# A change to a kernel

A Trainium2 kernel in Tile for eight cores. Each change is traced through the code before it is run; then its result is given, and at the end why.

## The reference

~~~python
import numpy as np
import jax
import jax.numpy as jnp
def _softmax(x, axis=-1):
    return jax.nn.softmax(x, axis=axis)
def _gelu(x):
    return jax.nn.gelu(x, approximate=True)
def _silu(x):
    return jax.nn.silu(x)
def _sigmoid(x):
    return jax.nn.sigmoid(x)
def _layernorm(x, axis=-1, eps=1e-05):
    m = jnp.mean(x, axis=axis, keepdims=True)
    v = jnp.var(x, axis=axis, keepdims=True)
    return (x - m) / jnp.sqrt(v + eps)
def _scatter_add(tgt, idx, src, axis=0):
    return tgt.at[idx].add(src)
def _segment_sum(src, seg, n):
    return jax.ops.segment_sum(src, seg, n)
kernel_name = 'mk_seq_postln_d1_jaxref_r8_e421c1'
def setup_float32(seed: int=0):
    np.random.seed(seed)
    _w = jnp.asarray
    def _L0_attn_setup():
        import jax, jax.numpy as jnp
        import numpy as np
        NEG_INF = -1e+30
        def rotary_pos_emb(x):
            B, T, H, D = x.shape
            exponents = (jnp.arange(0, D, 2)[:D // 2] // D).astype(jnp.float32)
            freqs = 1.0 / jnp.power(jnp.float32(1000.0), exponents)
            theta = jnp.arange(T, dtype=jnp.float32)[:, None] * freqs[None, :]
            cos = jnp.cos(theta)[None, :, None, :]
            sin = jnp.sin(theta)[None, :, None, :]
            xr = x.astype(jnp.float32).reshape(B, T, H, D // 2, 2)
            x0, x1 = (xr[..., 0], xr[..., 1])
            out = jnp.stack([x0 * cos - x1 * sin, x0 * sin + x1 * cos], axis=-1)
            return out.reshape(B, T, H, D).astype(x.dtype)
        def attention_fwd(x, wq, wk, wv, wo, n_heads=32):
            B, T, C = x.shape
            hd = C // n_heads
            xq = (x @ wq.T).reshape(B, T, n_heads, hd)
            xk = (x @ wk.T).reshape(B, T, n_heads, hd)
            xv = (x @ wv.T).reshape(B, T, n_heads, hd)
            xq = rotary_pos_emb(xq)
            xk = rotary_pos_emb(xk)
            scale = hd ** (-0.5)
            scores = jnp.einsum('bqhd,bkhd->bhqk', xq, xk) * scale
            causal = jnp.tril(jnp.ones((T, T), dtype=bool))
            scores = jnp.where(causal[None, None], scores, NEG_INF)
            probs = jax.nn.softmax(scores.astype(jnp.float32), axis=-1).astype(xq.dtype)
            out = jnp.einsum('bhqk,bkhd->bqhd', probs, xv).reshape(B, T, C)
            return out @ wo.T
        key = jax.random.key(0)
        ks = jax.random.split(key, 5)
        B, T, C = (2, 256, 512)
        s = 0.02
        return {'x': jax.random.normal(ks[0], (B, T, C), jnp.float32), 'wq': jax.random.normal(ks[1], (C, C), jnp.float32) * s, 'wk': jax.random.normal(ks[2], (C, C), jnp.float32) * s, 'wv': jax.random.normal(ks[3], (C, C), jnp.float32) * s, 'wo': jax.random.normal(ks[4], (C, C), jnp.float32) * s}
    _L0_attn_in = _L0_attn_setup()
    def _L0_ffn_setup():
        import jax, jax.numpy as jnp
        import numpy as np
        HIDDEN = 512
        INTER = 1376
        def _ternary_quantize(w):
            scale = jnp.mean(jnp.abs(w))
            return jnp.clip(jnp.round(w / scale), -1.0, 1.0) * scale
        key = jax.random.key(0)
        kx, kg, ku, kd = jax.random.split(key, 4)
        x = jax.random.normal(kx, (2, 256, HIDDEN), dtype=jnp.float32)
        w_gate = _ternary_quantize(jax.random.normal(kg, (INTER, HIDDEN), dtype=jnp.float32) * 0.02)
        w_up = _ternary_quantize(jax.random.normal(ku, (INTER, HIDDEN), dtype=jnp.float32) * 0.02)
        w_down = _ternary_quantize(jax.random.normal(kd, (HIDDEN, INTER), dtype=jnp.float32) * 0.02)
        return {'x': x, 'w_gate': w_gate, 'w_up': w_up, 'w_down': w_down}
    _L0_ffn_in = _L0_ffn_setup()
    _d = {'L0_attn_x': _L0_attn_in['x'], 'L0_attn_wq': _L0_attn_in['wq'], 'L0_attn_wk': _L0_attn_in['wk'], 'L0_attn_wv': _L0_attn_in['wv'], 'L0_attn_wo': _L0_attn_in['wo'], 'L0_ffn_w_gate': _L0_ffn_in['w_gate'], 'L0_ffn_w_up': _L0_ffn_in['w_up'], 'L0_ffn_w_down': _L0_ffn_in['w_down']}
    _x0 = _d['L0_attn_x']
    _d['L0_attn_x'] = jax.random.normal(jax.random.fold_in(jax.random.key(0), 1), (4, 256, 512), dtype=_x0.dtype)
    del _x0
    return _d
def reference_float32(L0_attn_x, L0_attn_wq, L0_attn_wk, L0_attn_wv, L0_attn_wo, L0_ffn_w_gate, L0_ffn_w_up, L0_ffn_w_down):
    def _L0_attn_ref(x, wq, wk, wv, wo):
        import jax, jax.numpy as jnp
        import numpy as np
        NEG_INF = -1e+30
        def rotary_pos_emb(x):
            B, T, H, D = x.shape
            exponents = (jnp.arange(0, D, 2)[:D // 2] // D).astype(jnp.float32)
            freqs = 1.0 / jnp.power(jnp.float32(1000.0), exponents)
            theta = jnp.arange(T, dtype=jnp.float32)[:, None] * freqs[None, :]
            cos = jnp.cos(theta)[None, :, None, :]
            sin = jnp.sin(theta)[None, :, None, :]
            xr = x.astype(jnp.float32).reshape(B, T, H, D // 2, 2)
            x0, x1 = (xr[..., 0], xr[..., 1])
            out = jnp.stack([x0 * cos - x1 * sin, x0 * sin + x1 * cos], axis=-1)
            return out.reshape(B, T, H, D).astype(x.dtype)
        def attention_fwd(x, wq, wk, wv, wo, n_heads=32):
            B, T, C = x.shape
            hd = C // n_heads
            xq = (x @ wq.T).reshape(B, T, n_heads, hd)
            xk = (x @ wk.T).reshape(B, T, n_heads, hd)
            xv = (x @ wv.T).reshape(B, T, n_heads, hd)
            xq = rotary_pos_emb(xq)
            xk = rotary_pos_emb(xk)
            scale = hd ** (-0.5)
            scores = jnp.einsum('bqhd,bkhd->bhqk', xq, xk) * scale
            causal = jnp.tril(jnp.ones((T, T), dtype=bool))
            scores = jnp.where(causal[None, None], scores, NEG_INF)
            probs = jax.nn.softmax(scores.astype(jnp.float32), axis=-1).astype(xq.dtype)
            out = jnp.einsum('bhqk,bkhd->bqhd', probs, xv).reshape(B, T, C)
            return out @ wo.T
        return attention_fwd(x, wq, wk, wv, wo)
    def _L0_ffn_ref(x, w_gate, w_up, w_down):
        import jax, jax.numpy as jnp
        import numpy as np
        HIDDEN = 512
        INTER = 1376
        def _ternary_quantize(w):
            scale = jnp.mean(jnp.abs(w))
            return jnp.clip(jnp.round(w / scale), -1.0, 1.0) * scale
        xf = x.astype(jnp.float32) / 128.0
        gate = jnp.einsum('bsh,ih->bsi', xf, w_gate)
        up = jnp.einsum('bsh,ih->bsi', xf, w_up)
        inter = jax.nn.silu(gate) * up
        inter_q = jnp.trunc(jnp.clip(inter * 128.0, -128.0, 127.0)).astype(jnp.int8)
        down = jnp.einsum('bsi,hi->bsh', inter_q.astype(jnp.float32), w_down)
        out = jnp.trunc(jnp.clip(down * 128.0, -128.0, 127.0)).astype(jnp.int8)
        return out
    x = L0_attn_x
    x = _layernorm(x + _L0_attn_ref(x, L0_attn_wq, L0_attn_wk, L0_attn_wv, L0_attn_wo), axis=-1)
    x = _layernorm(x + _L0_ffn_ref(x, L0_ffn_w_gate, L0_ffn_w_up, L0_ffn_w_down), axis=-1)
    return x
_drawn_inputs = setup_float32
def setup_float32(seed=0):
    import zlib
    import numpy as np
    out = dict(_drawn_inputs(seed))
    spreads = {}
    factors = {'L0_attn_wq': 8.0, 'L0_attn_wk': 7.902}
    for name, (base, spread) in spreads.items():
        noise = np.random.default_rng([zlib.crc32(name.encode()), seed]).standard_normal(out[name].shape)
        drawn = base * np.exp(spread * noise) if base else spread * noise
        out[name] = jnp.asarray(drawn.astype(out[name].dtype))
    for name, factor in factors.items():
        out[name] = (out[name] * factor).astype(out[name].dtype)
    return out
def setup_inputs():
    return {k: jnp.asarray(v).astype(jnp.bfloat16) for k, v in setup_float32(0).items()}
def reference(**inputs):
    out = reference_float32(**{k: v.astype(jnp.float32) for k, v in inputs.items()})
    return jax.tree.map(lambda v: v.astype(jnp.bfloat16), out)
~~~

## The kernel

This version passes the check below.

~~~python
import numpy as np
import ml_dtypes
from concourse import mybir
import concourse.bass as bass
BF = mybir.dt.bfloat16
F32 = mybir.dt.float32
I8 = mybir.dt.int8
ALU = mybir.AluOpType
ACTF = mybir.ActivationFunctionType
AX = mybir.AxisListType
BIG = -30000.0
CUT = 0.5 - 2.0 ** -17
EPS = 1e-5
INTER = 1376
NBLK = 11
def input_shard_spec():
    return {"L0_attn_x": (("core_a", "core_b"), None, None)}
def _tables():
    t = np.arange(256)
    cs = np.stack([np.cos(t.astype(np.float64)), np.sin(t.astype(np.float64))])
    ktab = np.broadcast_to(cs.reshape(1, 512), (128, 512))
    rows = [np.r_[0:64, 192:256], np.r_[64:128, 128:192]]
    f32_dyn = np.concatenate([np.broadcast_to(0.25 * cs[:, r].reshape(1, 256), (128, 256)) for r in rows], axis=0)
    bf_dyn = []
    for r in rows:
        mask = np.where(np.arange(256)[None, :] <= r[:, None], 0.0, BIG)
        cap = np.empty((128, 128))
        k = np.arange(128)[:, None]
        cap[:, :64] = np.where(k <= r[None, :64], 0.0, BIG)
        cap[:, 64:] = np.where(k + 128 <= r[None, 64:], 0.0, BIG)
        bf_dyn.append(np.concatenate([mask, cap.T], axis=1))
    bf_dyn = np.concatenate(bf_dyn, axis=0)
    eye = np.eye(128)
    R = np.zeros((128, 128))
    for i in range(0, 128, 2):
        R[i, i + 1] = 1
        R[i + 1, i] = -1
    folds = []
    for p in range(2):
        keep = ((np.arange(128) // 16) % 2 == p).astype(float)[None, :]
        for a, b in ((eye, R), (-R, eye)):
            folds += [a * keep, b * keep]
    sel, ssum = np.zeros((2, 128, 128)), np.zeros((2, 128, 128))
    for p in range(2):
        for r in range(4):
            for d in range(16):
                sel[p, 32 * r + d, 32 * r + 16 * p + d] = 1
                ssum[p, 32 * r + 16, 32 * r + 16 * p + d] = 1
    bf_st = np.concatenate([eye, eye[:, 64:]] + folds + [sel[0], sel[1], ssum[0], ssum[1]], axis=1)
    c = lambda a, d: np.ascontiguousarray(a.astype(d))
    return (c(ktab, np.float32), c(f32_dyn, np.float32),
            c(bf_dyn, ml_dtypes.bfloat16), c(bf_st, ml_dtypes.bfloat16))
def kernel(tc, ins, outs):
    nc = tc.nc
    out = outs[0]
    x = ins["L0_attn_x"]
    ktab_n, qtab_n, bfd_n, bfs_n = _tables()
    ktab_d = nc.inline_tensor(ktab_n, name="ktab")
    qtab_d = nc.inline_tensor(qtab_n, name="qtab")
    bfd_d = nc.inline_tensor(bfd_n, name="bfdyn")
    bfs_d = nc.inline_tensor(bfs_n, name="bfst")
    with tc.sbuf_pool(name="sb", bufs=1) as sb, tc.psum_pool(name="ps", bufs=1) as ps:
        half = nc.gpsimd.partition_id() % 2
        bfs = sb.tile([128, 1728], BF, name="bfs")
        ktab = sb.tile([128, 512], F32, name="ktab")
        qtab = sb.tile([128, 256], F32, name="qtab")
        bfd = sb.tile([128, 384], BF, name="bfd")
        xq = sb.tile([128, 512], BF, name="xq")
        xT = sb.tile([128, 4, 256], BF, name="xT")
        wkT = sb.tile([128, 4, 512], BF, name="wkT")
        wqT = sb.tile([128, 4, 512], BF, name="wqT")
        wvT = sb.tile([128, 4, 512], BF, name="wvT")
        woT = sb.tile([128, 4, 512], BF, name="woT")
        wgT = sb.tile([128, 4, INTER], BF, name="wgT")
        wuT = sb.tile([128, 4, INTER], BF, name="wuT")
        wdT = sb.tile([128, NBLK, 512], BF, name="wdT")
        nc.sync.dma_start_transpose(out=xT[:], in_=x[0])
        nc.sync.dma_start_transpose(out=wkT[:], in_=ins["L0_attn_wk"][:, :])
        nc.sync.dma_start_transpose(out=wqT[:], in_=ins["L0_attn_wq"][:, :])
        nc.sync.dma_start_transpose(out=wvT[:], in_=ins["L0_attn_wv"][:, :])
        nc.sync.dma_start_transpose(out=woT[:], in_=ins["L0_attn_wo"][:, :])
        nc.sync.dma_start_transpose(out=wgT[:], in_=ins["L0_ffn_w_gate"][:, :])
        nc.sync.dma_start_transpose(out=wuT[:], in_=ins["L0_ffn_w_up"][:, :])
        wd = ins["L0_ffn_w_down"]
        nc.sync.dma_start_transpose(out=wdT[:, 0:10, :], in_=wd[:, 0:1280])
        nc.sync.dma_start_transpose(out=wdT[:, 10:11, :], in_=wd[:, INTER - 128:INTER])
        nc.scalar.dma_start(out=bfs[:], in_=bfs_d[:, :])
        nc.scalar.dma_start(out=ktab[:], in_=ktab_d[:, :])
        nc.gpsimd.dma_start(out=xq[0:64, :], in_=x[0, bass.ds(half * 64, 64), :])
        nc.gpsimd.dma_start(out=xq[64:128, :], in_=x[0, bass.ds(192 - half * 64, 64), :])
        nc.gpsimd.dma_start(out=qtab[:], in_=qtab_d[bass.ds(half * 128, 128), :])
        nc.gpsimd.dma_start(out=bfd[:], in_=bfd_d[bass.ds(half * 128, 128), :])
        eye, eyeX = bfs[:, 0:128], bfs[:, 0:192]
        fold = [bfs[:, 192 + 128 * i:320 + 128 * i] for i in range(8)]
        sel = [bfs[:, 1216 + 128 * i:1344 + 128 * i] for i in range(2)]
        ssum = [bfs[:, 1472 + 128 * i:1600 + 128 * i] for i in range(2)]
        mask, cap = bfd[:, 0:256], bfd[:, 256:384]
        vS = sb.tile([128, 2, 32, 32], BF, name="vS")
        nc.gpsimd.memset(vS[:, :, :, 16:32], 1.0)
        mhalf = sb.tile([128, 1], F32, name="mhalf")
        nc.gpsimd.memset(mhalf[:], -0.5)
        S = ps.tile([128, 4, 512], F32, name="S")
        T = ps.tile([128, 4, 512], F32, name="T")
        MM = nc.tensor.matmul
        xqT = sb.tile([128, 4, 128], BF, name="xqT")
        xqp = T[:, 3, 0:256].bitcast(BF)
        for k in range(4):
            nc.tensor.transpose(xqp[:, 128 * k:128 * k + 128], xq[:, 128 * k:128 * k + 128], eye)
        nc.scalar.copy(xqT[:].rearrange("p a b -> p (a b)"), xqp)
        kS = sb.tile([128, 4, 2, 256], BF, name="kS")
        q4 = sb.tile([128, 2, 512], BF, name="q4")
        qS = sb.tile([128, 4, 512], BF, name="qS")
        negm = sb.tile([128, 4, 2, 4], BF, name="negm")
        P = sb.tile([128, 32, 192], BF, name="P")
        aP = sb.tile([128, 8, 128], BF, name="aP")
        pq = S[:, 0, :]
        for t in range(4):
            for k in range(4):
                MM(pq[:, 128 * t:128 * t + 128], wqT[:, k, 128 * t:128 * t + 128], xqT[:, k, :],
                   start=(k == 0), stop=(k == 3))
        for i in range(2):
            nc.vector.tensor_mul(q4[:, i, :].rearrange("p (t q) -> p t q", t=4),
                                 pq.rearrange("p (t q) -> p t q", t=4),
                                 qtab[:, 128 * i:128 * i + 128].unsqueeze(1).broadcast_to([128, 4, 128]))
        for i in range(4):
            MM(T[:, i, :], fold[2 * i], q4[:, 0, :], start=True, stop=False)
            MM(T[:, i, :], fold[2 * i + 1], q4[:, 1, :], start=False, stop=True)
            nc.scalar.copy(qS[:, i, :], T[:, i, :])
        def qop(t, p, i, r, c0, c1):
            return qS[32 * r:32 * r + 32, 2 * p + i, 128 * t + c0:128 * t + c1]
        def kop(t, i, r, c0, c1):
            return kS[32 * r:32 * r + 32, t, i, c0:c1]
        for t in range(4):
            pk = T[:, t % 2, 0:256]
            for k in range(4):
                MM(pk, wkT[:, k, 128 * t:128 * t + 128], xT[:, k, :], start=(k == 0), stop=(k == 3))
            nc.vector.tensor_mul(kS[:, t, :, :], pk.unsqueeze(1).broadcast_to([128, 2, 256]),
                                 ktab[:].rearrange("p (a b) -> p a b", a=2))
            for p in range(2):
                o = 256 * p
                for j in range(4):
                    MM(S[:, j, o:o + 256], eye, mask, start=True, stop=False)
                for i in range(2):
                    for j in range(4):
                        MM(S[:, j, o:o + 256], qop(t, p, i, j, 0, 128), kop(t, i, j, 0, 256),
                           start=False, stop=(i == 1))
                nc.vector.tensor_reduce(negm[:, t, p, :], S[:, :, o:o + 256], axis=AX.X,
                                        op=ALU.max, negate=True)
        for b in range(2):
            pv = T[:, 2 + b, :]
            for k in range(4):
                MM(pv, xT[:, k, 128 * b:128 * b + 128], wvT[:, k, :], start=(k == 0), stop=(k == 3))
            nc.scalar.copy(vS[:, b, :, 0:16], pv.rearrange("p (h d) -> p h d", d=16))
        for g in range(8):
            t, p = g // 2, g % 2
            o = 192 * (g % 2)
            for j in range(4):
                MM(T[:, j, o:o + 192], negm[:, t, p, j:j + 1].to_broadcast([128, 128]), eyeX, start=True, stop=False)
            for j in range(4):
                MM(T[:, j, o:o + 256].rearrange("p (a b) -> p a b", a=2)[:, :, 0:64], cap, eye, start=False, stop=False)
            for i in range(2):
                for j in range(4):
                    MM(T[:, j, o:o + 128], kop(t, i, j, 0, 128), qop(t, p, i, j, 0, 128), start=False, stop=False)
                for j in range(4):
                    MM(T[:, j, o + 128:o + 192], kop(t, i, j, 128, 256), qop(t, p, i, j, 64, 128), start=False, stop=(i == 1))
            Pg = P[:, 4 * g:4 * g + 4, :]
            nc.scalar.activation(Pg, T[:, :, o:o + 192], ACTF.Exp)
            pa = T[:, g % 4, 384:512]
            for j in range(4):
                h = 8 * t + 2 * j + p
                r = slice(32 * j, 32 * j + 32)
                MM(pa[r, :], vS[:, 0, h, :], P[:, 4 * g + j, 0:128], start=True, stop=False)
                MM(pa[r, 64:128], vS[:, 1, h, :], P[:, 4 * g + j, 128:192], start=False, stop=True)
            nc.scalar.copy(aP[:, g, :], pa)
        num = S[:, 0, :].rearrange("p (a b) -> p a b", a=4)
        den = S[:, 1, :].rearrange("p (a b) -> p a b", a=4)
        for p in range(2):
            MM(num, sel[p], aP[:, p::2, :], start=(p == 0), stop=(p == 1))
            MM(den, ssum[p], aP[:, p::2, :], start=(p == 0), stop=(p == 1))
        rden = sb.tile([128, 4, 128], F32, name="rden")
        aT = sb.tile([128, 4, 128], BF, name="aT")
        nc.vector.reciprocal(rden[:], den)
        nc.vector.tensor_mul(aT[:], num, rden[:])
        po = S[:, 2, :]
        for k in range(4):
            MM(po, aT[:, k, :], woT[:, k, :], start=(k == 0), stop=(k == 3))
        def layernorm(y, dsts, nm):
            st = sb.tile([128, 6], F32, name=nm + "st")
            mv = sb.tile([128, 2], F32, name=nm + "mv")
            ve = sb.tile([128, 1], F32, name=nm + "ve")
            rs = sb.tile([128, 1], F32, name=nm + "rs")
            nc.vector.bn_stats(st[:], y)
            nc.vector.bn_aggr(mv[:], st[:])
            nc.gpsimd.tensor_scalar(ve[:], mv[:, 1:2], EPS, None, ALU.add)
            nc.gpsimd.tensor_tensor(rs[:], ve[:], mhalf[:], ALU.pow)
            for d in dsts:
                nc.vector.tensor_scalar(d, y, mv[:, 0:1], rs[:], ALU.subtract, ALU.mult)
        y1 = sb.tile([128, 512], F32, name="y1")
        hb = sb.tile([128, 512], BF, name="hb")
        hf = sb.tile([128, 512], F32, name="hf")
        nc.vector.tensor_add(y1[:], po, xq[:])
        layernorm(y1[:], [hb[:], hf[:]], "l1")
        hp = S[:, 3, 0:256].bitcast(BF)
        hT = sb.tile([128, 4, 128], BF, name="hT")
        for k in range(4):
            nc.tensor.transpose(hp[:, 128 * k:128 * k + 128], hb[:, 128 * k:128 * k + 128], eye)
        nc.scalar.copy(hT[:].rearrange("p a b -> p (a b)"), hp)
        qb = sb.tile([128, NBLK, 128], BF, name="qb")
        pd = S[:, 3, :]
        groups = [(0, 4), (4, 8), (8, 11)]
        for gi, (b0, b1) in enumerate(groups):
            w = 128 * (b1 - b0)
            pg = T[:, 2 * (gi % 2), :]
            pu = T[:, 2 * (gi % 2) + 1, :]
            for b in range(b0, b1):
                c0 = 128 * b if b < 10 else INTER - 128
                sl = slice(128 * (b - b0), 128 * (b - b0) + 128)
                for k in range(4):
                    MM(pg[:, sl], wgT[:, k, c0:c0 + 128], hT[:, k, :], start=(k == 0), stop=(k == 3))
                for k in range(4):
                    MM(pu[:, sl], wuT[:, k, c0:c0 + 128], hT[:, k, :], start=(k == 0), stop=(k == 3))
            s = sb.tile([128, 512], F32, name=f"s{gi}")
            v = sb.tile([128, 512], F32, name=f"v{gi}")
            cl = sb.tile([128, 512], F32, name=f"cl{gi}")
            q8 = sb.tile([128, 512], I8, name=f"q8{gi}")
            nc.scalar.activation(s[:, :w], pg[:, :w], ACTF.Silu, scale=1.0 / 128)
            nc.vector.tensor_mul(v[:, :w], pu[:, :w], s[:, :w])
            nc.vector.tensor_scalar(cl[:, :w], v[:, :w], CUT, -CUT, ALU.min, ALU.max)
            nc.vector.tensor_sub(q8[:, :w], v[:, :w], cl[:, :w])
            nc.scalar.mul(qb[:, b0:b1, :].rearrange("p a b -> p (a b)"), q8[:, :w], 128.0)
        nc.gpsimd.memset(qb[0:32, 10, :], 0.0)
        for b in range(NBLK):
            MM(pd, qb[:, b, :], wdT[:, b, :], start=(b == 0), stop=(b == NBLK - 1))
        c2 = sb.tile([128, 512], F32, name="c2")
        q2 = sb.tile([128, 512], I8, name="q2")
        y2 = sb.tile([128, 512], F32, name="y2")
        ob = sb.tile([128, 512], BF, name="ob")
        nc.vector.tensor_scalar(c2[:], pd, CUT, -CUT, ALU.min, ALU.max)
        nc.vector.tensor_sub(q2[:], pd, c2[:])
        nc.vector.tensor_add(y2[:], hf[:], q2[:])
        layernorm(y2[:], [ob[:]], "l2")
        every = sb.tile([128, 8, 512], BF, name="every")
        with tc.collective(replica_groups=[list(range(8))], shared_outs=[every[:]], sems=1) as cc:
            (recv,) = cc.sems
            cc.remote_dma_broadcast_einops(every[:], ob[:], remote_sem=recv, repeat="R p f -> S p R f")
            cc.wait_inc(recv, 16, acquire=[every[:]])
        ev = every[:].rearrange("p (b h) c -> p h b c", h=2)
        od = out.rearrange("b (q p) c -> q p b c", p=64)
        for h in range(2):
            nc.sync.dma_start(out=od[h], in_=ev[0:64, h])
            nc.scalar.dma_start(out=od[3 - h], in_=ev[64:128, h])
~~~

## The check

Each version is built for the chip and then run in the instruction-level simulator with its race detector on. The run must end, and the outputs must be finite and agree with the reference within bounds. A version can fail by a data race, a semaphore race, a deadlock, NaN or inf, wrong values, a read of memory that it has not written, or a refusal by the build. The simulator fills memory that was never written with NaN and refuses most reads of bytes that still belong to an earlier tile. Tile gives a tile its slot at its first write; tiles of one tag take their slots in the order in which the code first writes them, while other ready work may be reordered; a deadlock over slots is found when the kernel is built.

## Change 1, to the kernel above

~~~diff
--- before.py
+++ after.py
@@ -13,184 +13,217 @@
 EPS = 1e-5
 INTER = 1376
 NBLK = 11
+BANK = 2048
 def input_shard_spec():
     return {"L0_attn_x": (("core_a", "core_b"), None, None)}
+def _bits(a):
+    return np.ascontiguousarray(a.astype(ml_dtypes.bfloat16)).view(np.float32)
 def _tables():
-    t = np.arange(256)
-    cs = np.stack([np.cos(t.astype(np.float64)), np.sin(t.astype(np.float64))])
-    ktab = np.broadcast_to(cs.reshape(1, 512), (128, 512))
-    rows = [np.r_[0:64, 192:256], np.r_[64:128, 128:192]]
-    f32_dyn = np.concatenate([np.broadcast_to(0.25 * cs[:, r].reshape(1, 256), (128, 256)) for r in rows], axis=0)
-    bf_dyn = []
-    for r in rows:
-        mask = np.where(np.arange(256)[None, :] <= r[:, None], 0.0, BIG)
-        cap = np.empty((128, 128))
-        k = np.arange(128)[:, None]
-        cap[:, :64] = np.where(k <= r[None, :64], 0.0, BIG)
-        cap[:, 64:] = np.where(k + 128 <= r[None, 64:], 0.0, BIG)
-        bf_dyn.append(np.concatenate([mask, cap.T], axis=1))
-    bf_dyn = np.concatenate(bf_dyn, axis=0)
+    t = np.arange(256).astype(np.float64)
+    cs = np.stack([np.cos(t), np.sin(t)], axis=1)
     eye = np.eye(128)
-    R = np.zeros((128, 128))
-    for i in range(0, 128, 2):
-        R[i, i + 1] = 1
-        R[i + 1, i] = -1
-    folds = []
-    for p in range(2):
-        keep = ((np.arange(128) // 16) % 2 == p).astype(float)[None, :]
-        for a, b in ((eye, R), (-R, eye)):
-            folds += [a * keep, b * keep]
-    sel, ssum = np.zeros((2, 128, 128)), np.zeros((2, 128, 128))
-    for p in range(2):
-        for r in range(4):
-            for d in range(16):
-                sel[p, 32 * r + d, 32 * r + 16 * p + d] = 1
-                ssum[p, 32 * r + 16, 32 * r + 16 * p + d] = 1
-    bf_st = np.concatenate([eye, eye[:, 64:]] + folds + [sel[0], sel[1], ssum[0], ssum[1]], axis=1)
-    c = lambda a, d: np.ascontiguousarray(a.astype(d))
-    return (c(ktab, np.float32), c(f32_dyn, np.float32),
-            c(bf_dyn, ml_dtypes.bfloat16), c(bf_st, ml_dtypes.bfloat16))
+    pm = ((np.arange(128)[:, None] // 16) % 2 == np.arange(2)[None, :]).astype(float)
+    st_f32 = np.concatenate([cs[:128], cs[128:], pm], axis=1)
+    static = np.concatenate([_bits(np.concatenate([eye, eye[:, :64]], axis=1)),
+                             st_f32.astype(np.float32)], axis=1)
+    dyn = []
+    for h in range(2):
+        qa, qb = 64 * h + np.arange(64), 192 - 64 * h + np.arange(64)
+        q = np.r_[qb, qa]
+        k = np.arange(128)
+        diag = np.concatenate([np.where(k[None, :] + 128 <= qb[:, None], 0.0, BIG),
+                               np.where(k[None, :] <= qa[:, None], 0.0, BIG)], axis=0)
+        dyn.append(np.concatenate([_bits(diag), (0.25 * cs[q]).astype(np.float32)], axis=1))
+    return np.ascontiguousarray(static), np.ascontiguousarray(np.concatenate(dyn, axis=0))
 def kernel(tc, ins, outs):
     nc = tc.nc
     out = outs[0]
     x = ins["L0_attn_x"]
-    ktab_n, qtab_n, bfd_n, bfs_n = _tables()
-    ktab_d = nc.inline_tensor(ktab_n, name="ktab")
-    qtab_d = nc.inline_tensor(qtab_n, name="qtab")
-    bfd_d = nc.inline_tensor(bfd_n, name="bfdyn")
-    bfs_d = nc.inline_tensor(bfs_n, name="bfst")
+    st_n, dy_n = _tables()
+    st_d = nc.inline_tensor(st_n, name="tabstatic")
+    dy_d = nc.inline_tensor(dy_n, name="tabcore")
+    MM = nc.tensor.matmul
     with tc.sbuf_pool(name="sb", bufs=1) as sb, tc.psum_pool(name="ps", bufs=1) as ps:
+        def bank(b, n=1, name=None, dt=F32):
+            return ps.tile([128, n, 512 if dt == F32 else 1024], dt, offset=b * BANK, name=name)
         half = nc.gpsimd.partition_id() % 2
-        bfs = sb.tile([128, 1728], BF, name="bfs")
-        ktab = sb.tile([128, 512], F32, name="ktab")
-        qtab = sb.tile([128, 256], F32, name="qtab")
-        bfd = sb.tile([128, 384], BF, name="bfd")
+        stf = sb.tile([128, 102], F32, name="stf")
+        dyf = sb.tile([128, 66], F32, name="dyf")
+        st, dy = stf[:].bitcast(BF), dyf[:].bitcast(BF)
         xq = sb.tile([128, 512], BF, name="xq")
         xT = sb.tile([128, 4, 256], BF, name="xT")
-        wkT = sb.tile([128, 4, 512], BF, name="wkT")
+        wkT = [sb.tile([128, 2, 512], BF, name=f"wkT{i}") for i in range(2)]
         wqT = sb.tile([128, 4, 512], BF, name="wqT")
         wvT = sb.tile([128, 4, 512], BF, name="wvT")
         woT = sb.tile([128, 4, 512], BF, name="woT")
         wgT = sb.tile([128, 4, INTER], BF, name="wgT")
         wuT = sb.tile([128, 4, INTER], BF, name="wuT")
         wdT = sb.tile([128, NBLK, 512], BF, name="wdT")
+        warm = sb.tile([128, 512], BF, name="warm")
+        nc.vector.memset(warm[:], 0.0)
+        wk = ins["L0_attn_wk"]
+        wd = ins["L0_ffn_w_down"]
         nc.sync.dma_start_transpose(out=xT[:], in_=x[0])
-        nc.sync.dma_start_transpose(out=wkT[:], in_=ins["L0_attn_wk"][:, :])
+        for i in range(2):
+            nc.sync.dma_start_transpose(out=wkT[i][:], in_=wk[:, 256 * i:256 * i + 256])
         nc.sync.dma_start_transpose(out=wqT[:], in_=ins["L0_attn_wq"][:, :])
         nc.sync.dma_start_transpose(out=wvT[:], in_=ins["L0_attn_wv"][:, :])
         nc.sync.dma_start_transpose(out=woT[:], in_=ins["L0_attn_wo"][:, :])
         nc.sync.dma_start_transpose(out=wgT[:], in_=ins["L0_ffn_w_gate"][:, :])
         nc.sync.dma_start_transpose(out=wuT[:], in_=ins["L0_ffn_w_up"][:, :])
-        wd = ins["L0_ffn_w_down"]
         nc.sync.dma_start_transpose(out=wdT[:, 0:10, :], in_=wd[:, 0:1280])
         nc.sync.dma_start_transpose(out=wdT[:, 10:11, :], in_=wd[:, INTER - 128:INTER])
-        nc.scalar.dma_start(out=bfs[:], in_=bfs_d[:, :])
-        nc.scalar.dma_start(out=ktab[:], in_=ktab_d[:, :])
-        nc.gpsimd.dma_start(out=xq[0:64, :], in_=x[0, bass.ds(half * 64, 64), :])
-        nc.gpsimd.dma_start(out=xq[64:128, :], in_=x[0, bass.ds(192 - half * 64, 64), :])
-        nc.gpsimd.dma_start(out=qtab[:], in_=qtab_d[bass.ds(half * 128, 128), :])
-        nc.gpsimd.dma_start(out=bfd[:], in_=bfd_d[bass.ds(half * 128, 128), :])
-        eye, eyeX = bfs[:, 0:128], bfs[:, 0:192]
-        fold = [bfs[:, 192 + 128 * i:320 + 128 * i] for i in range(8)]
-        sel = [bfs[:, 1216 + 128 * i:1344 + 128 * i] for i in range(2)]
-        ssum = [bfs[:, 1472 + 128 * i:1600 + 128 * i] for i in range(2)]
-        mask, cap = bfd[:, 0:256], bfd[:, 256:384]
-        vS = sb.tile([128, 2, 32, 32], BF, name="vS")
-        nc.gpsimd.memset(vS[:, :, :, 16:32], 1.0)
+        nc.scalar.dma_start(out=stf[:], in_=st_d[:, :])
+        nc.gpsimd.dma_start(out=xq[0:64, :], in_=x[0, bass.ds(192 - half * 64, 64), :])
+        nc.gpsimd.dma_start(out=xq[64:128, :], in_=x[0, bass.ds(half * 64, 64), :])
+        nc.gpsimd.dma_start(out=dyf[:], in_=dy_d[bass.ds(half * 128, 128), :])
+        eye, eyeX = st[:, 0:128], st[:, 0:192]
+        sf = stf[:, 96:102]
+        pmask = [sf[:, 4:5], sf[:, 5:6]]
+        diag = dy[:, 0:128]
+        qcs = dyf[:, 64:66]
+        vS = sb.tile([128, 2, 32, 17], BF, name="vS")
+        P = [sb.tile([128, 4, 256], BF, name=f"P{g}") for g in range(8)]
         mhalf = sb.tile([128, 1], F32, name="mhalf")
+        nc.gpsimd.memset(vS[:, :, :, 16:17], 1.0)
         nc.gpsimd.memset(mhalf[:], -0.5)
-        S = ps.tile([128, 4, 512], F32, name="S")
-        T = ps.tile([128, 4, 512], F32, name="T")
-        MM = nc.tensor.matmul
+        for g in range(8):
+            nc.gpsimd.memset(P[g][:, :, 192:256], 0.0)
+        wm = bank(0, name="wm")
+        for i in range(9):
+            MM(wm[:, 0, :], warm[:, 0:128], warm[:], start=True, stop=True)
         xqT = sb.tile([128, 4, 128], BF, name="xqT")
-        xqp = T[:, 3, 0:256].bitcast(BF)
+        kr = [sb.tile([128, 512], BF, name=f"kr{b}") for b in range(2)]
+        kt = [sb.tile([128, 512], F32, name=f"kt{b}") for b in range(2)]
+        qr = sb.tile([128, 512], BF, name="qr")
+        qt = sb.tile([128, 512], F32, name="qt")
+        kS = [sb.tile([128, 4, 128], BF, name=f"kS{b}") for b in range(2)]
+        qS = [sb.tile([128, 4, 128], BF, name=f"qS{p}") for p in range(2)]
+        def rope(pk, tmp, dst, cos, sin):
+            nc.scalar.mul(tmp[:], pk, sin)
+            pe = pk.rearrange("p (i e) -> p i e", e=2)
+            te = tmp[:].rearrange("p (i e) -> p i e", e=2)
+            de = dst[:].rearrange("p (i e) -> p i e", e=2)
+            nc.vector.scalar_tensor_tensor(de[:, :, 0], pe[:, :, 0], cos, te[:, :, 1], ALU.mult, ALU.subtract)
+            nc.vector.scalar_tensor_tensor(de[:, :, 1], pe[:, :, 1], cos, te[:, :, 0], ALU.mult, ALU.add)
+        pk = [bank(4 + b, name=f"pk{b}")[:, 0, :] for b in range(2)]
+        for i in range(2):
+            for b in range(2):
+                for k in range(2):
+                    MM(pk[b], xT[:, 2 * i + k, 128 * b:128 * b + 128], wkT[i][:, k, :],
+                       start=(i == 0 and k == 0), stop=(i == 1 and k == 1))
+        for b in range(2):
+            rope(pk[b], kt[b], kr[b], sf[:, 2 * b:2 * b + 1], sf[:, 2 * b + 1:2 * b + 2])
+        xqp = bank(7, name="xqp", dt=BF)[:, 0, 0:512]
         for k in range(4):
             nc.tensor.transpose(xqp[:, 128 * k:128 * k + 128], xq[:, 128 * k:128 * k + 128], eye)
-        nc.scalar.copy(xqT[:].rearrange("p a b -> p (a b)"), xqp)
-        kS = sb.tile([128, 4, 2, 256], BF, name="kS")
-        q4 = sb.tile([128, 2, 512], BF, name="q4")
-        qS = sb.tile([128, 4, 512], BF, name="qS")
-        negm = sb.tile([128, 4, 2, 4], BF, name="negm")
-        P = sb.tile([128, 32, 192], BF, name="P")
-        aP = sb.tile([128, 8, 128], BF, name="aP")
-        pq = S[:, 0, :]
+        nc.vector.tensor_copy(xqT[:].rearrange("p a b -> p (a b)"), xqp)
+        pq = bank(6, name="pq")[:, 0, :]
+        for k in range(4):
+            MM(pq, xqT[:, k, :], wqT[:, k, :], start=(k == 0), stop=(k == 3))
+        rope(pq, qt, qr, qcs[:, 0:1], qcs[:, 1:2])
+        for b in range(2):
+            kp = bank(4 + b, name=f"kp{b}", dt=BF)[:, 0, 0:512]
+            for t in range(4):
+                nc.tensor.transpose(kp[:, 128 * t:128 * t + 128], kr[b][:, 128 * t:128 * t + 128], eye)
+            nc.scalar.copy(kS[b][:].rearrange("p a b -> p (a b)"), kp)
+        qp = bank(7, name="qp", dt=BF)[:, 0, 0:512]
         for t in range(4):
-            for k in range(4):
-                MM(pq[:, 128 * t:128 * t + 128], wqT[:, k, 128 * t:128 * t + 128], xqT[:, k, :],
-                   start=(k == 0), stop=(k == 3))
-        for i in range(2):
-            nc.vector.tensor_mul(q4[:, i, :].rearrange("p (t q) -> p t q", t=4),
-                                 pq.rearrange("p (t q) -> p t q", t=4),
-                                 qtab[:, 128 * i:128 * i + 128].unsqueeze(1).broadcast_to([128, 4, 128]))
-        for i in range(4):
-            MM(T[:, i, :], fold[2 * i], q4[:, 0, :], start=True, stop=False)
-            MM(T[:, i, :], fold[2 * i + 1], q4[:, 1, :], start=False, stop=True)
-            nc.scalar.copy(qS[:, i, :], T[:, i, :])
-        def qop(t, p, i, r, c0, c1):
-            return qS[32 * r:32 * r + 32, 2 * p + i, 128 * t + c0:128 * t + c1]
-        def kop(t, i, r, c0, c1):
-            return kS[32 * r:32 * r + 32, t, i, c0:c1]
-        for t in range(4):
-            pk = T[:, t % 2, 0:256]
-            for k in range(4):
-                MM(pk, wkT[:, k, 128 * t:128 * t + 128], xT[:, k, :], start=(k == 0), stop=(k == 3))
-            nc.vector.tensor_mul(kS[:, t, :, :], pk.unsqueeze(1).broadcast_to([128, 2, 256]),
-                                 ktab[:].rearrange("p (a b) -> p a b", a=2))
-            for p in range(2):
-                o = 256 * p
-                for j in range(4):
-                    MM(S[:, j, o:o + 256], eye, mask, start=True, stop=False)
-                for i in range(2):
-                    for j in range(4):
-                        MM(S[:, j, o:o + 256], qop(t, p, i, j, 0, 128), kop(t, i, j, 0, 256),
-                           start=False, stop=(i == 1))
-                nc.vector.tensor_reduce(negm[:, t, p, :], S[:, :, o:o + 256], axis=AX.X,
-                                        op=ALU.max, negate=True)
-        for b in range(2):
-            pv = T[:, 2 + b, :]
+            nc.tensor.transpose(qp[:, 128 * t:128 * t + 128], qr[:, 128 * t:128 * t + 128], eye)
+        nc.scalar.mul(qS[0][:].rearrange("p a b -> p (a b)"), qp, pmask[0])
+        nc.vector.tensor_scalar(qS[1][:].rearrange("p a b -> p (a b)"), qp, pmask[1], None, ALU.mult)
+        def vproj(b):
+            pv = bank(4 + b, name=f"pv{b}")[:, 0, :]
             for k in range(4):
                 MM(pv, xT[:, k, 128 * b:128 * b + 128], wvT[:, k, :], start=(k == 0), stop=(k == 3))
             nc.scalar.copy(vS[:, b, :, 0:16], pv.rearrange("p (h d) -> p h d", d=16))
+        S = [bank(2 * s, 2, name=f"S{s}") for s in range(2)]
+        negm = [sb.tile([128, 4], BF, name=f"negm{g}") for g in range(8)]
+        for s in range(2):
+            nc.vector.memset(S[s][64:128].rearrange("p r (a c) -> p r a c", a=2)[:, :, :, 0:128], BIG)
+        def smax(g):
+            t, s = g // 2, g % 2
+            for rr in range(2):
+                for p in range(2):
+                    MM(S[s][:, rr, 256 * p + 128:256 * p + 256], eye, diag,
+                       start=(p == 0), stop=False, skip_group_check=True)
+            for p in range(2):
+                for rr in range(2):
+                    r = slice(64 * s + 32 * rr, 64 * s + 32 * rr + 32)
+                    o = 256 * p
+                    MM(S[s][0:64, rr, o:o + 128], qS[p][r, t, 0:64], kS[0][r, t, :],
+                       start=False, stop=True, skip_group_check=True)
+                    MM(S[s][64:128, rr, o + 128:o + 256], qS[p][r, t, 64:128], kS[0][r, t, :],
+                       start=False, stop=True, skip_group_check=True)
+                    MM(S[s][0:64, rr, o + 128:o + 256], qS[p][r, t, 0:64], kS[1][r, t, :],
+                       start=False, stop=True, skip_group_check=True)
+            nc.vector.tensor_reduce(negm[g][:].rearrange("p (r a) -> p r a", r=2),
+                                    S[s][:].rearrange("p r (a c) -> p r a c", a=2),
+                                    axis=AX.X, op=ALU.max, negate=True)
+        T = {}
+        def score(g):
+            t, s = g // 2, g % 2
+            T[g] = bank(4 + 2 * s, 2, name=f"T{g}")
+            for rr in range(2):
+                for p in range(2):
+                    o = 192 * p
+                    MM(T[g][:, rr, o:o + 192], negm[g][:, 2 * rr + p:2 * rr + p + 1].to_broadcast([128, 128]),
+                       eyeX, start=(p == 0), stop=False, skip_group_check=True)
+            for rr in range(2):
+                for p in range(2):
+                    o = 192 * p
+                    MM(T[g][:, rr, o + 64:o + 192], diag, st[:, 64:192], start=False, stop=False, skip_group_check=True)
+            for p in range(2):
+                for rr in range(2):
+                    r = slice(64 * s + 32 * rr, 64 * s + 32 * rr + 32)
+                    o = 192 * p
+                    MM(T[g][:, rr, o:o + 128], kS[0][r, t, :], qS[p][r, t, :],
+                       start=False, stop=True, skip_group_check=True)
+                    MM(T[g][:, rr, o + 128:o + 192], kS[1][r, t, :], qS[p][r, t, 0:64],
+                       start=False, stop=True, skip_group_check=True)
+            nc.scalar.activation(P[g][:, :, 0:192].rearrange("p (r a) c -> p r a c", r=2),
+                                 T[g][:, :, 0:384].rearrange("p r (a c) -> p r a c", a=2), ACTF.Exp)
+        rsum = sb.tile([128, 32], F32, name="rsum")
+        an = [sb.tile([128, 128], BF, name=f"an{t}") for t in range(4)]
+        aT = [sb.tile([128, 128], BF, name=f"aT{t}") for t in range(4)]
+        def pvmul(g):
+            t, s = g // 2, g % 2
+            o = T[g][:, 0, 384:452].rearrange("p (h d) -> p h d", d=17)
+            for j in range(4):
+                for b in range(2):
+                    MM(o[:, j, :], P[g][:, j, 128 * b:128 * b + 128], vS[:, b, 4 * g + j, :],
+                       start=(j == 0 and b == 0), stop=(b == 1), skip_group_check=True)
+            rs = rsum[:, 4 * g:4 * g + 4]
+            nc.vector.reciprocal(rs.unsqueeze(2), o[:, :, 16:17])
+            nc.vector.tensor_mul(an[t][:, 64 * s:64 * s + 64].rearrange("p (h d) -> p h d", d=16),
+                                 o[:, :, 0:16], rs.unsqueeze(2).broadcast_to([128, 4, 16]))
+        smax(0)
+        smax(1)
+        vproj(0)
+        vproj(1)
         for g in range(8):
-            t, p = g // 2, g % 2
-            o = 192 * (g % 2)
-            for j in range(4):
-                MM(T[:, j, o:o + 192], negm[:, t, p, j:j + 1].to_broadcast([128, 128]), eyeX, start=True, stop=False)
-            for j in range(4):
-                MM(T[:, j, o:o + 256].rearrange("p (a b) -> p a b", a=2)[:, :, 0:64], cap, eye, start=False, stop=False)
-            for i in range(2):
-                for j in range(4):
-                    MM(T[:, j, o:o + 128], kop(t, i, j, 0, 128), qop(t, p, i, j, 0, 128), start=False, stop=False)
-                for j in range(4):
-                    MM(T[:, j, o + 128:o + 192], kop(t, i, j, 128, 256), qop(t, p, i, j, 64, 128), start=False, stop=(i == 1))
-            Pg = P[:, 4 * g:4 * g + 4, :]
-            nc.scalar.activation(Pg, T[:, :, o:o + 192], ACTF.Exp)
-            pa = T[:, g % 4, 384:512]
-            for j in range(4):
-                h = 8 * t + 2 * j + p
-                r = slice(32 * j, 32 * j + 32)
-                MM(pa[r, :], vS[:, 0, h, :], P[:, 4 * g + j, 0:128], start=True, stop=False)
-                MM(pa[r, 64:128], vS[:, 1, h, :], P[:, 4 * g + j, 128:192], start=False, stop=True)
-            nc.scalar.copy(aP[:, g, :], pa)
-        num = S[:, 0, :].rearrange("p (a b) -> p a b", a=4)
-        den = S[:, 1, :].rearrange("p (a b) -> p a b", a=4)
-        for p in range(2):
-            MM(num, sel[p], aP[:, p::2, :], start=(p == 0), stop=(p == 1))
-            MM(den, ssum[p], aP[:, p::2, :], start=(p == 0), stop=(p == 1))
-        rden = sb.tile([128, 4, 128], F32, name="rden")
-        aT = sb.tile([128, 4, 128], BF, name="aT")
-        nc.vector.reciprocal(rden[:], den)
-        nc.vector.tensor_mul(aT[:], num, rden[:])
-        po = S[:, 2, :]
-        for k in range(4):
-            MM(po, aT[:, k, :], woT[:, k, :], start=(k == 0), stop=(k == 3))
+            score(g)
+            if g + 2 < 8:
+                smax(g + 2)
+            if g >= 1:
+                pvmul(g - 1)
+        pvmul(7)
+        scr = sb.tile([128, 1], F32, name="scr")
+        nc.scalar.activation(scr[:], P[7][:, 3, 191:192], ACTF.Silu)
+        for t in range(4):
+            ap = bank(t % 2, name=f"ap{t}", dt=BF)[:, 0, 0:128]
+            nc.tensor.transpose(ap, an[t][:], eye)
+            nc.vector.tensor_copy(aT[t][:], ap)
+        po = bank(2, name="po")[:, 0, :]
+        for k in range(4):
+            MM(po, aT[k][:], woT[:, k, :], start=(k == 0), stop=(k == 3))
         def layernorm(y, dsts, nm):
-            st = sb.tile([128, 6], F32, name=nm + "st")
+            bs = sb.tile([128, 6], F32, name=nm + "st")
             mv = sb.tile([128, 2], F32, name=nm + "mv")
             ve = sb.tile([128, 1], F32, name=nm + "ve")
             rs = sb.tile([128, 1], F32, name=nm + "rs")
-            nc.vector.bn_stats(st[:], y)
-            nc.vector.bn_aggr(mv[:], st[:])
+            nc.vector.bn_stats(bs[:], y)
+            nc.vector.bn_aggr(mv[:], bs[:])
             nc.gpsimd.tensor_scalar(ve[:], mv[:, 1:2], EPS, None, ALU.add)
             nc.gpsimd.tensor_tensor(rs[:], ve[:], mhalf[:], ALU.pow)
             for d in dsts:
@@ -200,37 +233,42 @@
         hf = sb.tile([128, 512], F32, name="hf")
         nc.vector.tensor_add(y1[:], po, xq[:])
         layernorm(y1[:], [hb[:], hf[:]], "l1")
-        hp = S[:, 3, 0:256].bitcast(BF)
+        hp = bank(3, name="hp", dt=BF)[:, 0, 0:512]
         hT = sb.tile([128, 4, 128], BF, name="hT")
         for k in range(4):
             nc.tensor.transpose(hp[:, 128 * k:128 * k + 128], hb[:, 128 * k:128 * k + 128], eye)
         nc.scalar.copy(hT[:].rearrange("p a b -> p (a b)"), hp)
-        qb = sb.tile([128, NBLK, 128], BF, name="qb")
-        pd = S[:, 3, :]
-        groups = [(0, 4), (4, 8), (8, 11)]
+        qb = [sb.tile([128, 4, 128], BF, name=f"qb{i}") for i in range(4)]
+        groups = [(0, 4), (4, 8), (8, 10), (10, 11)]
+        gub = [(4, 5), (6, 7), (0, 1), (2, 2)]
         for gi, (b0, b1) in enumerate(groups):
             w = 128 * (b1 - b0)
-            pg = T[:, 2 * (gi % 2), :]
-            pu = T[:, 2 * (gi % 2) + 1, :]
-            for b in range(b0, b1):
-                c0 = 128 * b if b < 10 else INTER - 128
-                sl = slice(128 * (b - b0), 128 * (b - b0) + 128)
-                for k in range(4):
-                    MM(pg[:, sl], wgT[:, k, c0:c0 + 128], hT[:, k, :], start=(k == 0), stop=(k == 3))
-                for k in range(4):
-                    MM(pu[:, sl], wuT[:, k, c0:c0 + 128], hT[:, k, :], start=(k == 0), stop=(k == 3))
+            if gi < 3:
+                pg = bank(gub[gi][0], name=f"pg{gi}")[:, 0, 0:w]
+                pu = bank(gub[gi][1], name=f"pu{gi}")[:, 0, 0:w]
+            else:
+                both = bank(2, name="pgu")[:, 0, :]
+                pg, pu = both[:, 0:w], both[:, 256:256 + w]
+            for ps_, wt in ((pg, wgT), (pu, wuT)):
+                for b in range(b0, b1):
+                    c0 = 128 * b if b < 10 else INTER - 128
+                    sl = slice(128 * (b - b0), 128 * (b - b0) + 128)
+                    for k in range(4):
+                        MM(ps_[:, sl], wt[:, k, c0:c0 + 128], hT[:, k, :], start=(k == 0), stop=(k == 3))
             s = sb.tile([128, 512], F32, name=f"s{gi}")
             v = sb.tile([128, 512], F32, name=f"v{gi}")
             cl = sb.tile([128, 512], F32, name=f"cl{gi}")
             q8 = sb.tile([128, 512], I8, name=f"q8{gi}")
-            nc.scalar.activation(s[:, :w], pg[:, :w], ACTF.Silu, scale=1.0 / 128)
-            nc.vector.tensor_mul(v[:, :w], pu[:, :w], s[:, :w])
+            nc.scalar.activation(s[:, :w], pg, ACTF.Silu, scale=1.0 / 128)
+            nc.vector.tensor_mul(v[:, :w], pu, s[:, :w])
             nc.vector.tensor_scalar(cl[:, :w], v[:, :w], CUT, -CUT, ALU.min, ALU.max)
             nc.vector.tensor_sub(q8[:, :w], v[:, :w], cl[:, :w])
-            nc.scalar.mul(qb[:, b0:b1, :].rearrange("p a b -> p (a b)"), q8[:, :w], 128.0)
-        nc.gpsimd.memset(qb[0:32, 10, :], 0.0)
-        for b in range(NBLK):
-            MM(pd, qb[:, b, :], wdT[:, b, :], start=(b == 0), stop=(b == NBLK - 1))
+            nc.scalar.mul(qb[gi][:, 0:b1 - b0, :].rearrange("p a b -> p (a b)"), q8[:, :w], 128.0)
+        nc.gpsimd.memset(qb[3][0:32, 0, :], 0.0)
+        pd = bank(3, name="pd")[:, 0, :]
+        for gi, (b0, b1) in enumerate(groups):
+            for b in range(b0, b1):
+                MM(pd, qb[gi][:, b - b0, :], wdT[:, b, :], start=(b == 0), stop=(b == NBLK - 1))
         c2 = sb.tile([128, 512], F32, name="c2")
         q2 = sb.tile([128, 512], I8, name="q2")
         y2 = sb.tile([128, 512], F32, name="y2")
@@ -247,5 +285,5 @@
         ev = every[:].rearrange("p (b h) c -> p h b c", h=2)
         od = out.rearrange("b (q p) c -> q p b c", p=64)
         for h in range(2):
-            nc.sync.dma_start(out=od[h], in_=ev[0:64, h])
-            nc.scalar.dma_start(out=od[3 - h], in_=ev[64:128, h])
+            nc.sync.dma_start(out=od[3 - h], in_=ev[0:64, h])
+            nc.scalar.dma_start(out=od[h], in_=ev[64:128, h])
~~~

### Trace

1. Hunks, in the diff's order.
 - `_tables`: two f32 tables, [128,102] and [256,66], holding bf16 bits plus cos/sin and masks.
 - Head: `bank(b, n)` makes PSUM tiles at `offset=b * BANK`. `wkT` is split in two, `xq` halves swap, and `warm`, `vS` (17 wide) and `P` (256 wide) appear.
 - Projections: K and Q come out with tokens on partitions, go through `rope`, then are transposed into `kS`, `qS`.
 - Attention: `smax` on S0/S1 (banks 0-1, 2-3), `score` on T (4-5, 6-7), `pvmul` in T columns 384:452, then `ap`, `po`.
 - FFN: four groups, banks (4,5), (6,7), (0,1), (2,2); `pd` in bank 3.
 - Output: `od[3 - h]` and `od[h]` swap.

2. Table widths. 192 bf16 make 96 f32, plus cs 2+2 and pm 2: 102, so `sf = stf[:, 96:102]` is exact. 128 bf16 make 64, plus 2: 66, so `qcs = dyf[:, 64:66]` is exact. Eye bits viewed as f32 include subnormals, but only a copying DMA handles them as f32 with no cast; TensorE reads the bf16 view.

3. Row order. `q = np.r_[qb, qa]` with qb starting at 192-64h matches `xq[0:64, :]` from `192 - half * 64`. In 64-row chunks qb is chunk 3-h and qa is chunk h, as in `od[3 - h]` from `ev[0:64, h]`. The swap is consistent.

4. Rope. All exponents are 0 by `//`, so theta = t. `tmp = pk*sin`; even gets x0·cos − x1·sin, odd gets x1·cos + x0·sin. Each `scalar_tensor_tensor` has one PSUM tensor and one SBUF tensor, so the rule of at most one PSUM tensor input holds. `nc.scalar.mul(tmp[:], pk, sin)` passes a [128,1] operand: the Trainium skill states that the ACTIVATE scale may be a per-partition pointer. Whether this method forwards an AP is not printed; that is a residual build risk.

5. K projection, run by hand. `i=0,b=0,k=0` starts pk0 in bank 4 and `b=1` starts pk1 in bank 5; `i=1,k=1` stops each. `wkT[i][:, k, :]` is feature block 2i+k, matching `xT[:, 2 * i + k, ...]`. Output is [tokens,512], one bank. The bf16 transposes write contiguous 128-column runs into BF tiles, dtype matching.

6. Does the S accumulation survive the written bits? For bank rr, the p=0 diag has start=True: it clears the whole bank's bits and writes columns 128:256. The p=1 diag, start=False, finds clear bits and overwrites 384:512. Then `S[s][0:64, rr, o:o + 128]` meets clear bits and overwrites; `[64:128, ..., o + 128:o + 256]` and `[0:64, ..., o + 128:o + 256]` meet set bits and add to diag. The Trainium skill says that start clears bits, not data, so the BIG memset at partitions 64:128, columns 0:128 and 256:384, stays through g=0,2,4,6. No matmul writes there. Every element that `tensor_reduce` reads is written.

7. Is the mask right? Rows 0:64 are qb ≥ 128: block 0 is unmasked, block 1 uses k+128<=qb. Rows 64:128 are qa < 128: block 0 uses k<=qa, block 1 is absent and BIG stands in its place. The BIG sits in the columns that block 0 occupies for rows 0:64, which a maximum does not mind.

8. Could start=False matmuls overtake the start one, their columns being disjoint? At g=0 the diag needs `st`, `dyf` and the memset, while `qS` itself needs `dyf` through `qcs` and a long chain. At g≥2 all wait for the earlier reduce and are ready together, in code order. The matmuls keep program order on TensorE, so nothing printed inverts them.

9. Row tiles: two of one tiling mode, unordered, into one bank and quadrant collide. Bank (s, rr) receives only K=32 rows 64s+32rr, plus full-height matmuls; T likewise. s=1,rr=1 gives row 96 into bank 3 or 7 only. Outputs at 0 and 64 are different column tiles on disjoint partitions, which is permitted.

10. T. `negm` times `eyeX` puts −max[q] in 192 columns; p=1 is start=False on cleared bits at 192:384. `diag` with `st[:, 64:192]` gives q=64..127 at columns 64:128 and q=0..63 at 128:192, the two masked parts. Scores then add. Exp reads 2×2×192 into `P[g][:, :, 0:192]`; head is 4g+2rr+p = 4g+j, agreeing with `pmask` and `vS[:, b, 4 * g + j, :]`.

11. `pvmul`: the second block uses P columns 128:256, of which 192:256 come from the gpsimd memset: q 64..127 get zero. Start only at j=0,b=0; j=1..3 find clear bits and overwrite, b=1 adds. It overwrites nothing live, for it depends on the exp that read T. 4×17=68 fits 384:452. `an` columns 64s+16j equal feature 128t+64s+16j, so `aT[t]` pairs with `woT[:, t, :]`.

12. Bank lifetimes. Banks 4/5: pk, kp, pv, T0, T2, T4, T6, pg0/pu0. 6/7: pq, xqp, qp, T1...T7, pg1/pu1. 0/1: wm, S0, ap, pg2/pu2. 2/3: S1, po, hp, pgu, pd. `pvmul(0)` is traced at g=1, before `score(2)`, so T0 is freed in time. Could T0 take bank 4 before pv0? `pvmul(0)` needs vS, and T0 would hold the bank: a cycle. But `vproj` stands earlier in code and of its inputs needs only xT, loaded first, and wvT, queued straight after wqT, while T0 needs the Q chain, smax(0) and its reduce. Unlikely. An S0 memset overtaking wm only delays a tile nobody reads.

13. Group 3: pg at 0:128 and pu at 256:384 share bank 2. pu's start clears bits after pg has stopped; data stays. ACT reading pg against PE writing pu is in one tile, and same-bank accesses of two engines in a tile are serialized. `qb[3][0:32, 0, :]` is zeroed after its write and before `pd`, keeping the overlap of block 10 out.

14. Other reads: `scr` is a throwaway Silu on a written P element. `negm` in bf16 shifts numerator and denominator alike. `rsum` stays positive because each row's maximum survives.

15. Weighing. No step produced a fault. The riskiest access is the reduce over the memset part of S across repeated starts; it closes on the memset covering exactly the unwritten columns and on start clearing only bits. Remaining doubt lies in fixed-offset tile ordering (T0 against pv0) and in the AP argument of `scalar.mul`. The forecast is a pass.

Verdict before the run: it passes the check (chance of passing: 82 in 100).

### Result

The version passed the check.

## Why change 1 passed

A near version produced NaN or inf:

~~~text
concourse.bass_interp.WorkerFailure: Worker process crashed during simulation: 1 (exit code 1), 2 (exit code 1), 4 (exit code 1), 6 (exit code 1), 7 (exit code 1), 8 (exit code 1)
Worker 1 raised bass_rust.NonfiniteError: tabstatic has 3 nan elements, 0.011488970588235293%
(The other workers' errors are in this exception's `raised`, and on stderr.)
~~~

From that version to this one:

~~~diff
--- before.py
+++ after.py
@@ -18,5 +18,5 @@
     return {"L0_attn_x": (("core_a", "core_b"), None, None)}
 def _bits(a):
-    return np.ascontiguousarray(a.astype(np.float32)).view(ml_dtypes.bfloat16)
+    return np.ascontiguousarray(a.astype(ml_dtypes.bfloat16)).view(np.float32)
 def _tables():
     t = np.arange(256).astype(np.float64)
@@ -25,6 +25,6 @@
     pm = ((np.arange(128)[:, None] // 16) % 2 == np.arange(2)[None, :]).astype(float)
     st_f32 = np.concatenate([cs[:128], cs[128:], pm], axis=1)
-    static = np.concatenate([eye.astype(ml_dtypes.bfloat16), eye[:, :64].astype(ml_dtypes.bfloat16),
-                             _bits(st_f32)], axis=1)
+    static = np.concatenate([_bits(np.concatenate([eye, eye[:, :64]], axis=1)),
+                             st_f32.astype(np.float32)], axis=1)
     dyn = []
     for h in range(2):
@@ -34,5 +34,5 @@
         diag = np.concatenate([np.where(k[None, :] + 128 <= qb[:, None], 0.0, BIG),
                                np.where(k[None, :] <= qa[:, None], 0.0, BIG)], axis=0)
-        dyn.append(np.concatenate([diag.astype(ml_dtypes.bfloat16), _bits(0.25 * cs[q])], axis=1))
+        dyn.append(np.concatenate([_bits(diag), (0.25 * cs[q]).astype(np.float32)], axis=1))
     return np.ascontiguousarray(static), np.ascontiguousarray(np.concatenate(dyn, axis=0))
 def kernel(tc, ins, outs):
@@ -48,6 +48,7 @@
             return ps.tile([128, n, 512 if dt == F32 else 1024], dt, offset=b * BANK, name=name)
         half = nc.gpsimd.partition_id() % 2
-        st = sb.tile([128, 204], BF, name="st")
-        dy = sb.tile([128, 132], BF, name="dy")
+        stf = sb.tile([128, 102], F32, name="stf")
+        dyf = sb.tile([128, 66], F32, name="dyf")
+        st, dy = stf[:].bitcast(BF), dyf[:].bitcast(BF)
         xq = sb.tile([128, 512], BF, name="xq")
         xT = sb.tile([128, 4, 256], BF, name="xT")
@@ -73,13 +74,13 @@
         nc.sync.dma_start_transpose(out=wdT[:, 0:10, :], in_=wd[:, 0:1280])
         nc.sync.dma_start_transpose(out=wdT[:, 10:11, :], in_=wd[:, INTER - 128:INTER])
-        nc.scalar.dma_start(out=st[:], in_=st_d[:, :])
+        nc.scalar.dma_start(out=stf[:], in_=st_d[:, :])
         nc.gpsimd.dma_start(out=xq[0:64, :], in_=x[0, bass.ds(192 - half * 64, 64), :])
         nc.gpsimd.dma_start(out=xq[64:128, :], in_=x[0, bass.ds(half * 64, 64), :])
-        nc.gpsimd.dma_start(out=dy[:], in_=dy_d[bass.ds(half * 128, 128), :])
+        nc.gpsimd.dma_start(out=dyf[:], in_=dy_d[bass.ds(half * 128, 128), :])
         eye, eyeX = st[:, 0:128], st[:, 0:192]
-        sf = st[:, 192:204].bitcast(F32)
+        sf = stf[:, 96:102]
         pmask = [sf[:, 4:5], sf[:, 5:6]]
         diag = dy[:, 0:128]
-        qcs = dy[:, 128:132].bitcast(F32)
+        qcs = dyf[:, 64:66]
         vS = sb.tile([128, 2, 32, 17], BF, name="vS")
         P = [sb.tile([128, 4, 256], BF, name=f"P{g}") for g in range(8)]
~~~

The shared table carries two dtypes, and here one part is stored under the other's type. That is where it could break most easily.

The near version declared the table bf16 and stored the float32 cos/sin through `_bits`, with `.view(ml_dtypes.bfloat16)`. The low 16 bits of a float32 are arbitrary. Where bits 7 to 14 are all ones and the rest of that half's mantissa is not zero, the half reads as a bf16 NaN.

The message names `tabstatic`. Its tile was [128, 204], or 26112 elements, and 3/26112 is exactly the 0.011488970588235293% printed. The upper halves of values in [-1, 1], and both halves of the 0/1 mask, cannot be NaN, so the three are low halves of cos or sin. The simulator tests what a copying DMA reads, in the dtype of the view through which it is read; the near version's copy read `st_d[:, :]` with no bitcast, so as bf16.

The passing version declares float32 and packs the bf16 part with `.view(np.float32)`. That part holds only 0, 1 and, in `_bits(diag)`, `BIG`. No such pair has an all-ones exponent: an identity pair is at worst a subnormal, and a `BIG` pair is finite. `sf = stf[:, 96:102]` and `qcs = dyf[:, 64:66]` then read real float32, while TensorE reads bf16 through `stf[:].bitcast(BF)`. On a chip the near version's same-dtype copy would likely move the same bits unharmed; not run.

The trace in hindsight. Step 2 came nearest. It checked the widths and noted that the identity pairs become subnormals which only a copy handles as float32. It did not ask whether any pair, the `BIG` ones included, is NaN or infinite, which is the risk the near version met.

Steps 6, 7 and 9 to 11 close the accumulation, masking, row-tile and head-order risks soundly.



The pass settles one doubt for the build and simulator: `nc.scalar.mul` accepts a [128, 1] operand (step 4). That the fixed-offset tiles `T0` and `pv0` make no cycle (step 12) follows from a rule of Tile: overlapping tiles placed by offset keep their first writes in program order, each waiting for the last use of the tiles written earlier on its bytes, and `pv0` is written before `T0` in the code. Step 12 had closed this on "Unlikely", a guess about scheduling, and by the same rule the `S0` memset cannot overtake `wm`, as its remark supposed.

To carry over. When a change packs float32 and bf16 data into one table, check the bit patterns under the dtype of each view through which they are read, the copy's included: halves of arbitrary float32 values can be bf16 NaN, while pairs of a few known bf16 constants can be shown finite as float32.
